# A change to a kernel

A Trainium2 kernel in raw Bass. Each change is traced through the code before it is run; then its result is given, and at the end why.

## The inputs

From the reference program:

~~~python
kernel_name = 'mk_macaron_d1_jaxref_r4_9a4957'
~~~

The reference program's inputs, by name, type and shape:

~~~text
L0_attn_x: float32 [4, 1024, 256]
L0_attn_ln_w: float32 [256]
L0_attn_ln_b: float32 [256]
L0_attn_W_in: float32 [256, 1120]
L0_attn_conv_w: float32 [4, 1, 544]
L0_attn_conv_b: float32 [544]
L0_attn_A_log: float32 [64]
L0_attn_Dp: float32 [64]
L0_attn_dt_bias: float32 [64]
L0_attn_rms_w: float32 [512]
L0_attn_W_out: float32 [512, 256]
L0_ffn_router_w: float32 [8, 256]
L0_ffn_w1: float32 [8, 256, 512]
L0_ffn_w2: float32 [8, 512, 256]
~~~

## The kernel

This version passes the check below. Parts that the changes do not touch are left out, as marked.

~~~python
import math
from contextlib import ExitStack
import concourse.bass as bass
from concourse import mybir
F32, F16, U8 = mybir.dt.float32, mybir.dt.float16, mybir.dt.uint8
U32, I32 = mybir.dt.uint32, mybir.dt.int32
ALU = mybir.AluOpType
ACT = mybir.ActivationFunctionType
AX = mybir.AxisListType
ds = bass.ds
P = 128
B, T, D = 4, 1024, 256
E, HID = 8, 512
QT = P // B
NT = B * T // P
KD, KH = D // P, HID // P
HT = NT // 2
CAP = HT * P + P
TILES = (2 * HT * P + E * (P - 1)) // P
NS = 48
WSCALE = 64.0
# ... lines 22 to 25 left out
DI, DS_, DC, NH = 512, 16, 4, 64
HP = DI // NH
NB = DI // P
C_ID, C_HALF, C_QM, C_IOTA, C_ECAP, C_TAB, C_OCT, C_TOK, C_PAD = range(9)
GT_, NG = 4, 8
HG = NG // 2
PACK, THREE = 8, 3
XIN, YB, HB = 8, 3, 3
ROW = 2 * D + 6
SPARE = TILES - 2 * HT
# ... lines 36 to 42 stand in the diff
ASCALE = 128.0
A_LOG_MAX = 88.0
LOG1P = ((0.4144192636013031, -0.962152361869812, 0.0742628201842308),
# ... lines 46 to 48 left out
C_W = [P, P, QT, E, E, NS, NS, 2 * (NT + 1), 2 * TILES]
C_OFF = [sum(C_W[:i]) for i in range(len(C_W) + 1)]
V_LNW, V_LNB, V_CW, V_CB, V_RMS, V_DTB, V_DP, V_AL = range(8)
V_W = [KD, KD, (NB + 1) * DC, NB + 1, NB, NH, NB, NH]
V_OFF = [sum(V_W[:i]) for i in range(len(V_W) + 1)]
def uses(ring, place):
# ... lines 55 to 73 stand in the diff
            return ctx.enter_context(nc.sbuf_tensor(name, shape, dt))
        def sem(name):
            return ctx.enter_context(nc.semaphore(name))
# ... lines 77 to 83 left out
        X = sb("X", [P, NT * D])
        rw = sb("rw", [P, KD * E])
        cst = sb("cst", [P, C_OFF[-1]])
        cst16 = sb("cst16", [P, 6 * P], F16)
        def const(i, n=None):
            return cst[:, C_OFF[i]:C_OFF[i] + (n or C_W[i])]
# ... lines 90 to 100 left out
        used = [0]
# ... lines 102 to 108 left out
        used[0] = 0
# ... lines 110 to 115 left out
        lg = sb("lg", [P, GT_ * E])
        mx = sb("mx", [P, GT_ * E])
        ix = sb("ix", [P, GT_ * E], U32)
        ixf = sb("ixf", [P, 2 * GT_])
        oh = sb("oh", [P, 2 * GT_ * E])
        ohb = [sb(f"ohb{p}", [P, GT_ * E], F16) for p in range(2)]
        dm = [sb(f"dm{p}", [P, GT_]) for p in range(2)]
        ed = [sb(f"ed{p}", [P, GT_]) for p in range(2)]
        den = sb("den", [P, GT_])
        rk = sb("rk", [P, GT_ * E])
        prod = sb("prod", [P, 2 * GT_ * E])
        counted = [sb(f"counted{p}", [P, E]) for p in range(2)]
        slotf = sb("slotf", [P, 2 * GT_])
        sloti = [sb(f"sloti{p}", [P, 2 * GT_], U32) for p in range(4)]
        didx = sb("didx", [P, NIDX], U32)
        place = [sb(f"place{p}", [P, 3 * NTAKE]) for p in range(2)]
        wts = sb("wts", [P, 2 * NT])
        zrow = sb("zrow", [P, ROW], F16)
        cnt = sb("cnt", [P, E])
        padi = [sb(f"padi{p}", [1, E], I32) for p in range(2)]
        nti = sb("nti", [P, E], I32)
        ntf = sb("ntf", [P, 2 * E])
        cum = sb("cum", [P, E])
        skip = sb("skip", [P, E])
        tabf = [sb(f"tabf{p}", [P, 2 * NS]) for p in range(2)]
        pairf = sb("pairf", [1, NS // THREE])
        tabi = [sb(f"tabi{p}", [1, NS // THREE], I32) for p in range(2)]
        octf = sb("octf", [1, NS + NS // PACK])
        octi = [sb(f"octi{p}", [1, NS // PACK], I32) for p in range(2)]
        used[0] = 0
# ... lines 146 to 159 stand in the diff
        yg = [sb(f"yg{p}", [P, 2 * D]) for p in range(2)]
        st = sb("st", [P, 6 * GT_])
        used[0] = 0
# ... lines 163 to 166 left out
        used[0] = experts_end
        diagD = carve(DI)
        upto = carve(QT * P, F16)
        used[0] = 0
# ... lines 171 to 187 left out
        negA = sb("negA", [P, NH])
# ... lines 189 to 198 left out
        v_ = sb("v_", [P, NH])
        vabs = sb("vabs", [P, NH])
        e_ = sb("e_", [P, NH])
        sq = sb("sq", [P, len(LOG1P) * NH])
        centre = sb("centre", [P, len(LOG1P)])
        q_ = sb("q_", [P, NH])
        a_ = sb("a_", [P, NH])
        dt_ = [sb(f"dt{p}", [P, NH]) for p in range(2)]
# ... lines 207 to 210 left out
        ma = sb("ma", [P, 6 + 2 + 2 + 2 + 2])
        mss = sb("mss", [P, 3])
        s = {}
        def S(name):
            if name not in s:
                s[name] = sem(name)
            return s[name]
        def hold(eng, name):
            eng.sem_inc(S(f"held_{name}"), 1)
        def until(routing, label):
            for at in routing:
                if at == label:
                    return
        def Xk(k):
            return X[:, ds(k * D, D)] if not isinstance(k, int) else X[:, k * D:(k + 1) * D]
        def tail(t):
            return t[:, 2 * D:ROW].bitcast(F32)
        def row(t, k, n):
            return t[:, ds(k * n, n)]
        xv = a["x"].rearrange("b (k t) d -> k b t d", t=QT)
        ov = out.rearrange("b (k t) d -> k b t d", t=QT)
        NCHUNK = E
        def sync_load(sp):
# ... lines 234 to 258 stand in the diff
            return n, w["h"][:, at:at + 512], w["l"][:, at:at + 512], stage[n % NSTAGE][:, j * 512:(j + 1) * 512]
        def split_high(act, k):
            n, hi, lo, raw = weight_part(k)
            act.wait_ge(S(f"stage_in{n % NSTAGE}"), 16 * (n // NSTAGE + 1))
            act.activation(hi, raw, ACT.Copy, scale=WSCALE).then_inc(S("high_done"), 1)
        def split_low(dve, k):
            n, hi, lo, raw = weight_part(k)
            dve.wait_ge(S("high_done"), k + 1)
            m = dve.scalar_tensor_tensor(out=lo, in0=raw, scalar=WSCALE, in1=hi, op0=ALU.mult, op1=ALU.subtract)
# ... lines 268 to 279 stand in the diff
                by_half = rwf[:, :].rearrange("p (c two e) -> p c two e", two=2, e=E)
                dve.scalar_tensor_tensor(out=by_half[:, :, 1], in0=rw[:, :].rearrange("p (c e) -> p c e", e=E), scalar=WSCALE,
                                         in1=by_half[:, :, 0], op0=ALU.mult, op1=ALU.subtract).then_inc(S("rw_low"), 1)
# ... lines 283 to 300 stand in the diff
                dve.wait_ge(S("rstd"), g0 + g + 1)
                for h in range(2):
                    q = 2 * g0 + pair(g, h)
                    for x in range(2):
                        k = g * GT_ + 2 * h + x
                        m = dve.tensor_scalar(xh[q % 4][:, x * D:(x + 1) * D], Xk(k), row(mv, k, 2)[:, 0:1], row(rstd, k, 1),
                                              ALU.subtract, ALU.mult)
                    m.then_inc(S("xh"), 1)
            def low(g):
                d = drow[g % HG].rearrange("p (j c) -> p j c", c=ROW)
                for h in range(2):
                    q = 2 * g0 + pair(g, h)
                    dve.wait_ge(S("hi"), q + 1)
                    dve.tensor_tensor(d[:, 2 * h:2 * h + 2, D:2 * D], xh[q % 4].rearrange("p (j c) -> p j c", c=D),
                                      d[:, 2 * h:2 * h + 2, 0:D], ALU.subtract).then_inc(S("lo"), 1)
            oh4 = oh[:, :].rearrange("p (j two e) -> p j two e", two=2, e=E)
# ... lines 317 to 404 stand in the diff
            stats(1)
            yield ("stats", 1)
            if r:
                dve.wait_ge(S("m_intra"), NT)
            norm(0)
            low(0)
            for g in range(NG):
                if g + 2 < NG:
                    stats(g + 2)
                    yield ("stats", g + 2)
                if g + 1 < NG:
                    norm(g + 1)
                    yield ("norm", g + 1)
                choose(g)
                yield ("choose", g)
                if g + 1 < NG:
                    low(g + 1)
                    yield ("low", g + 1)
                place_rows(g)
# ... lines 424 to 434 stand in the diff
        logit_ps, rank_ps = banks[2][:, 0:GT_ * 2 * E], banks[3][:, 0:(GT_ + 1) * E]
        def route_act(act, r):
            g0 = r * NG
            if r == 0:
                act.wait_ge(S("const_in"), 48)
                by_half = rwf[:, :].rearrange("p (c two e) -> p c two e", two=2, e=E)
                act.activation(by_half[:, :, 0], rw[:, :].rearrange("p (c e) -> p c e", e=E), ACT.Copy, scale=WSCALE)\
                    .then_inc(S("rw_high"), 1)
            def turned_rows(g):
                for h in range(2):
                    q = 2 * g0 + pair(g, h)
# ... lines 446 to 449 left out
            def rows(g):
                d = drow[g % HG].rearrange("p (j c) -> p j c", c=ROW)
                if g0 + g >= HG:
                    act.wait_ge(S(f"scat_{g % HG}"), 16 * 2 * GT_ * ((g0 + g) // HG))
# ... lines 454 to 461 left out
            def ratio(g):
                act.wait_ge(S("dm"), g0 + g + 1)
                act.activation(ed[g % 2][:, :], dm[g % 2][:, :], ACT.Exp, scale=1.0 / WSCALE).then_inc(S("ed"), 1)
# ... lines 465 to 481 left out
        def route_pe(pe, r):
            g0 = r * NG
# ... lines 484 to 486 left out
            def turned_rows(g):
                for h in range(2):
# ... lines 489 to 493 left out
                    for x in range(2):
                        for c in range(2 * KD):
                            at = (2 * h + x) * ROW + c * P
# ... lines 497 to 499 left out
            def logits(g):
                for h in range(2):
                    q = 2 * g0 + pair(g, h)
                    pe.wait_ge(S("xt"), q + 1)
                    if g0 + g:
                        pe.wait_ge(S("ohb"), g0 + g)
# ... lines 506 to 512 left out
            def ranks(g):
                pe.wait_ge(S("ohb"), g0 + g + 1)
                if g0 + g:
                    pe.wait_ge(S("slot"), g0 + g)
# ... lines 517 to 537 left out
        def route_pool(pool, r):
            g0 = r * NG
# ... lines 540 to 542 left out
            def power_of(g):
                pool.wait_ge(S("var"), g0 + g + 1)
                hold(pool, "pool")
                pool.tensor_tensor(row(rstd, g, GT_), row(var, g, GT_), row(mhalf, g, GT_), ALU.pow).then_inc(S("rstd"), 1)
            def spare(p):
                hold(pool, "pool")
                for i in range(SPARE):
                    pool.dma_start(disp[p][E * CAP + i * P:E * CAP + (i + 1) * P, :], zrow[:, :]).then_inc(S(f"spare{p}"), 16)
# ... lines 551 to 553 left out
            if r == 0:
# ... lines 555 to 558 left out
                pool.tensor_copy(tail(zrow)[:, 0:2], const(C_TOK)[:, 2 * NT:]).then_inc(S("zrow_set"), 1)
# ... lines 560 to 562 left out
            for g in range(NG):
                if g + 2 < NG:
                    power_of(g + 2)
                    yield ("power", g + 2)
                pool.wait_ge(S("slot"), g0 + g + 1)
                pool.wait_ge(S("lo"), 2 * g0 + pair(g, 1) + 1)
                pool.wait_ge(S("tok"), g0 + g + 1)
                hold(pool, "pool")
                for i in range(2 * GT_):
                    j = i // 2
                    pool.indirect_dma_start(disp[g // HG], bass.IndirectOffsetOnAxis(ap=sloti[g % HG][:, i:i + 1], axis=0),
                                            drow[g % HG][:, j * ROW:(j + 1) * ROW], None).then_inc(S(f"scat_{g % HG}"), 16)
                    yield ("sent", g, i)
        def pads(eng, q, experts):
            eng.wait_ge(S("zrow_set"), 2)
            eng.wait_ge(S("pad"), q + 1)
# ... lines 579 to 585 stand in the diff
                if t % THREE == 0:
                    words[0] = sp.value_load(tabi[q % 2][0:1, t // THREE:t // THREE + 1], min_val=0, max_val=UNITS ** THREE - 1)
                unit = words[0] >> (UNITS.bit_length() - 1) * (t % THREE)
                if t % THREE < THREE - 1:
                    unit = unit & (UNITS - 1)
                reg = sp.alloc_register(f"row_{q}_{t}")
                sp.reg_add(reg, sp.to_reg(sp.snap(unit * P)), 0)
                return sp.snap(reg, donate=True, min_val=0, max_val=E * CAP + (SPARE - 1) * P)
            for s in range(2 * TILES):
# ... lines 595 to 601 stand in the diff
                    sp.wait_ge(S("padded"), 16 * E * (q + 1))
# ... lines 603 to 608 stand in the diff
                    sp.wait_ge(S("didx"), late * NTAKES + was // NTAKE + 1)
                i = t % XIN
                sp.dma_start(xTh[i].rearrange("p (c t) -> p c t", t=P), disp[p][ds(at, P), 0:2 * D], transpose=True)\
                    .then_inc(S(f"xin_{i}"), 16)
                sp.dma_start(xtail[i], disp[p][ds(at, P), 2 * D:ROW]).then_inc(S(f"xin_{i}"), 16)
                if r and p and LATE <= t < LATE + HT:
# ... lines 615 to 624 stand in the diff
                pool.wait_ge(S("ysb"), n + 1)
                hold(pool, "pool")
                pool.indirect_dma_start(ychosen, bass.IndirectOffsetOnAxis(ap=didx[:, t % NIDX:t % NIDX + 1], axis=0),
# ... lines 628 to 637 stand in the diff
                p, t = s // TILES, s % TILES
                if t == 0:
                    pe.wait_ge(S("table"), 2 * r + p + 1)
                    pe.wait_ge(S("stage_used"), 4 * NCHUNK)
                if t % PACK == 0:
                    w = t // PACK
                    words[p, w] = pe.value_load(octi[p][0:1, w:w + 1], min_val=0, max_val=E ** PACK - 1)
                e = (words[p, t // PACK] >> (3 * (t % PACK))) & (E - 1)
                base[s] = pe.to_reg(pe.snap(e * STEP, min_val=0, max_val=(E - 1) * STEP))
            def places(s, offsets, at):
                regs = [pe.alloc_register(f"w_{r}_{s}_{at}_{o}") for o in offsets]
                for reg, o in zip(regs, offsets):
                    pe.reg_add(reg, base[s], at + o)
                return {o: pe.snap(reg, donate=True, min_val=at + o, max_val=at + o + (E - 1) * STEP,
# ... lines 652 to 682 left out
            for s in range(2 * TILES + 3):
                if s < 2 * TILES:
                    expert(s)
                if 1 <= s <= 2 * TILES:
# ... lines 687 to 689 left out
                if s - 1 in PE_AT:
                    until(routing, PE_AT[s - 1])
        def up_ps(n):
# ... lines 693 to 706 stand in the diff
                if n >= 2 and n % 2 == 0:
                    act.wait_ge(S("hq"), n // 2)
                act.activation(hr[n % 2][:, :], up_ps(n)[:, :], ACT.Relu, scale=1.0 / WSCALE).then_inc(S("hr"), 1)
# ... lines 710 to 717 left out
            def yout(s):
                n = 2 * r * TILES + s
# ... lines 720 to 723 left out
            for s in range(2 * TILES + 2):
                if s < 2 * TILES:
                    relu(s)
                if s >= 2:
# ... lines 728 to 742 stand in the diff
                    dve.wait_ge(S(f"xin_{t % XIN}"), 32 * (t // XIN + 1 + q * uses(XIN, t % XIN)))
                    if q or t >= NIDX:
                        n = (q, t - NIDX) if t >= NIDX else (q - 1, before_tile(NIDX, t))
# ... lines 746 to 761 stand in the diff
                    if n >= 2:
                        dve.wait_ge(S("hl"), n - 1)
                    dve.tensor_tensor(hq[0][:, :], hr[0][:, :], hr[0][:, :], ALU.mult).then_inc(S("hq"), 1)
                    dve.wait_ge(S("hq"), n // 2 + 1)
                else:
                    dve.wait_ge(S("hq_act"), n // 2 + 1)
                dve.wait_ge(S("hh"), n + 1)
# ... lines 769 to 775 stand in the diff
                if t % NTAKE == 1:
# ... lines 777 to 784 stand in the diff
            for p in range(YB):
                eng.wait_ge(S(f"yst_{p}"), 16 * len(range(p, (q + 1) * TILES, YB)))
# ... lines 787 to 790 left out
        def combine_sync(sp):
            all_stored(sp, 3)
            for k in range(HT, NT):
                combine_load(sp, k)
        def combine(dve, k):
            y = yl[k % NYL]
            dve.wait_ge(S(f"yl_{k % NYL}"), 16 * (k // NYL + 1))
            dve.scalar_tensor_tensor(out=Xk(k), in0=y[:, 0:D], scalar=row(wts, 2 * k, 1), in1=Xk(k),
                                     op0=ALU.mult, op1=ALU.add).then_inc(S("xhalf"), 1)
            dve.wait_ge(S("xhalf"), k + 1)
            dve.scalar_tensor_tensor(out=Xk(k), in0=y[:, D:2 * D], scalar=row(wts, 2 * k + 1, 1), in1=Xk(k),
                                     op0=ALU.mult, op1=ALU.add).then_inc(S("yl_used"), 1)
# ... lines 803 to 805 left out
        def store_rows(act, g):
            n = NT // 8
            act.wait_ge(S("yl_used"), n * (g + 1))
            for b in range(B):
                act.dma_start(out[b].rearrange("(k t) d -> t k d", t=QT)[:, g * n:(g + 1) * n, :],
                              X[b * QT:(b + 1) * QT, g * n * D:(g + 1) * n * D].rearrange("t (k d) -> t k d", d=D))\
                    .then_inc(S("stored"), 16)
# ... lines 813 to 829 left out
        def after(eng, name, count):
            if count > 0:
                eng.wait_ge(S(name), count)
# ... lines 833 to 837 left out
        v_ps = banks[0][:, 2 * P:2 * P + NH]
        sums_ps = banks[0][:, 2 * P + NH:2 * P + 3 * NH + NH // 2]
# ... lines 840 to 846 stand in the diff
                dve.memset(centre[:, n:n + 1], c)
            dve.memset(one[:, :], 1.0)
            dve.tensor_copy(rest_of_bias[:, :], vc(V_DTB)[0:1, :]).then_inc(S("m_one"), 1)
            for n in range(3):
# ... lines 851 to 854 left out
                dve.tensor_tensor(rest_of_bias[:, :], rest_of_bias[:, :], part, ALU.subtract).then_inc(S("m_one"), 1)
            dve.tensor_scalar(negA[:, :], vc(V_AL), A_LOG_MAX, None, ALU.min).then_inc(S("m_alog"), 1)
            for j in range(NB):
                dve.tensor_scalar(wo[:, j * D:(j + 1) * D], wo[:, j * D:(j + 1) * D], vc(V_RMS, j, 1), None, ALU.mult)\
                    .then_inc(S("m_wo"), 1)
            for j in range(NB):
                dve.tensor_scalar(diagD[:, j * P:(j + 1) * P], ident, vc(V_DP, j, 1), 0.5, ALU.mult, ALU.mult)\
                    .then_inc(S("m_wo"), 1)
# ... lines 863 to 877 stand in the diff
                dve.wait_ge(S("m_ra"), k + 1)
                after(dve, "m_xm", k)
                dve.tensor_scalar(xn[:, :], Xk(k), ma[:, 6:7], ma[:, 11:12], ALU.subtract, ALU.mult).then_inc(S("m_xn"), 1)
                dve.tensor_scalar(ma[:, 12:13], ma[:, 10:11], 1.0, None, ALU.add).then_inc(S("m_shift"), 1)
                dve.scalar_tensor_tensor(out=ma[:, 13:14], in0=ma[:, 6:7], scalar=-1.0, in1=ma[:, 10:11],
# ... lines 883 to 902 stand in the diff
                dve.wait_ge(S("m_Ub"), k + 1)
                for c in range(DC - 1):
                    for j in range(NB + 1):
# ... lines 906 to 908 left out
                        dve.scalar_tensor_tensor(out=o, in0=taps(p, c, QT)[:, j], scalar=vc(V_CW, j * DC + c, 1), in1=o,
                                                 op0=ALU.mult, op1=ALU.add).then_inc(S("m_tap"), 1)
            def silu(k):
                p = k % 2
                dve.wait_ge(S("m_th"), k + 1)
                dve.scalar_tensor_tensor(out=th[:, :], in0=th[:, :], scalar=1.0, in1=cv[p][:, :],
                                         op0=ALU.add, op1=ALU.mult).then_inc(S("m_si"), 1)
            def masked(k):
                n = B * DS_
                dve.wait_ge(S("m_si"), k + 1)
                dve.tensor_tensor(bm[:, :], th[0:n, NB * P:], const(C_HALF)[0:n, :], ALU.mult).then_inc(S("m_g"), 1)
                dve.tensor_tensor(cm[k % 2][0:n, :], th[n:2 * n, NB * P:], const(C_HALF)[n:2 * n, :], ALU.mult)\
                    .then_inc(S("m_g"), 1)
            def own_batch(k):
                dve.wait_ge(S("m_g"), 2 * (k + 1))
                dve.tensor_reduce(cmc[k % 2][:, :], cm[k % 2][0:B * DS_, :].rearrange("p (b t) -> p t b", b=B),
                                  mybir.AxisListType.X, ALU.add).then_inc(S("m_cmc"), 1)
            def pairs(k):
                dve.wait_ge(S("m_cbp"), k + 1)
                dve.tensor_tensor(cb[k % 2][:, :], cb_ps, const(C_QM), ALU.mult).then_inc(S("m_cb"), 1)
# ... lines 929 to 933 left out
            def gate_in(k):
                dve.wait_ge(S("m_tz"), k + 1)
                dve.scalar_tensor_tensor(out=gz[k % 2][:, :], in0=tz[:, :], scalar=1.0, in1=banks[3][:, :],
                                         op0=ALU.add, op1=ALU.mult).then_inc(S("m_gz"), 1)
# ... lines 938 to 961 left out
            def gate(k):
# ... lines 963 to 965 left out
                dve.tensor_tensor(G[:, :], yi[p][:, :], gz[p][:, :], ALU.mult).then_inc(S("m_G"), 1)
# ... lines 967 to 1001 left out
        def mamba_pool(pool, routing):
# ... lines 1003 to 1006 left out
            def deviation(k):
                pool.wait_ge(S("m_va"), k + 1)
                hold(pool, "pool")
                pool.tensor_tensor(ma[:, 10:12], ma[:, 8:10], mhalf[:, 0:2], ALU.pow).then_inc(S("m_ra"), 1)
# ... lines 1011 to 1019 left out
            def add_out(k):
                pool.wait_ge(S("m_x"), k + 1)
                pool.wait_ge(S("m_xm"), k + 1)
                pool.dma_start(Xk(k), xo[k % 2][:, :], accum_op=ALU.add).then_inc(S("m_xout"), 16)
            def add_carried(k):
                pool.wait_ge(S("m_yd"), k + 1)
                pool.wait_ge(S("m_yi"), k + 1)
                pool.dma_start(yi[k % 2][:, :], yc[:, :], accum_op=ALU.add).then_inc(S("m_car"), 16)
            def add_state(k):
                pool.wait_ge(S("m_hn"), k + 1)
                pool.wait_ge(S("m_Hd"), k + 1)
                pool.dma_start(Hs[:, :], hn[:, :], accum_op=ALU.add).then_inc(S("m_state"), 16)
            def add_turned(k):
# ... lines 1033 to 1035 left out
                pool.dma_start(yi[p][:, :], turned_y[p * P:(p + 1) * P, :], accum_op=ALU.add).then_inc(S("m_sum"), 16)
            def add_choice(k, j):
                pool.wait_ge(S("m_yg"), 2 * k + j + 1)
                after(pool, "m_xsum", 16 * (2 * k + j))
                pool.dma_start(Xk(k), yg[k % 2][:, j * D:(j + 1) * D], accum_op=ALU.add).then_inc(S("m_xsum"), 16)
# ... lines 1041 to 1090 left out
        def mamba_act(act, routing):
            act.wait_ge(S("m_in"), 16 * 6)
            act.wait_ge(S("m_alog"), 2)
            act.activation(negA[:, :], negA[:, :], ACT.Exp).then_inc(S("m_expA"), 1)
            def choices(k):
                p = k % 2
                act.wait_ge(S(f"yg_{p}"), 16 * (k // 2 + 1))
                for j in range(2):
                    act.activation(yg[p][:, j * D:(j + 1) * D], yg[p][:, j * D:(j + 1) * D], ACT.Identity,
                                   scale=row(wts, 2 * k + j, 1)).then_inc(S("m_yg"), 1)
            def sums(k):
                act.wait_ge(S("m_ep"), k + 1)
                after(act, "m_Hd", k)
                act.activation(ee[:, :], sums_ps, ACT.Exp, scale=1.0 / ASCALE).then_inc(S("m_ee"), 1)
# ... lines 1105 to 1122 left out
            def shifted(k):
                act.wait_ge(S("m_shift"), 2 * (k + 1))
                act.activation(Xk(k), Xk(k), ACT.Identity, scale=ma[:, 12:13], bias=ma[:, 13:14]).then_inc(S("m_xm"), 1)
# ... lines 1126 to 1143 left out
            def steps(k):
# ... lines 1145 to 1147 left out
                act.activation(v_[:, :], v_ps, ACT.Copy).then_inc(S("m_v"), 1)
# ... lines 1149 to 1241 left out
        def mamba_pe(pe, routing):
# ... lines 1243 to 1252 left out
            def sums(k):
# ... lines 1254 to 1258 left out
                for r in range(2):
                    rows = slice(r * B * DS_, (r + 1) * B * DS_)
# ... lines 1261 to 1267 left out
            def inter(k):
# ... lines 1269 to 1271 left out
                for r in range(2):
                    rows = slice(r * B * DS_, (r + 1) * B * DS_)
# ... lines 1274 to 1423 left out
        def _(pool):
            routing = route_pool(pool, 0)
            experts_store(pool, 0, routing)
            routing = route_pool(pool, 1)
            mamba_pool(pool, routing)
# ... lines 1429 to 1439 stand in the diff
            routing = route_pe(pe, 0)
            experts_pe(pe, 0, routing)
            routing = route_pe(pe, 1)
# ... lines 1443 to 1468 left out
def kernel(**inputs):
# ... lines 1470 to 1476 left out
    cw = g["attn_conv_w"][:, 0, channels].reshape(DC, NB + 1, P).transpose(2, 1, 0).reshape(P, -1)
    cbias = g["attn_conv_b"][channels].reshape(NB + 1, P).T
    rows = [np.broadcast_to(g[n], (P, NH)) for n in ("attn_dt_bias", "attn_A_log")]
# ... lines 1480 to 1497 left out
~~~

## The check

Each version is built for the chip and then run in the instruction-level simulator with its race detector on. The run must end, and the outputs must be finite and agree with the reference within bounds. A version can fail by a data race, a semaphore race, a deadlock, NaN or inf, wrong values, a read of memory that it has not written, or a refusal by the build. The simulator fills memory that was never written with NaN and refuses most reads of bytes that still belong to an earlier tile. The race detector takes semaphore waits and drains, with what follows from them, as order. Queue order serves between TensorE's matmuls and transposes, except in the row-tile case below; on another engine it does not order a compute instruction's write after an earlier compute instruction's read, whatever the distance. It also counts as data races, when nothing orders them, two engines on one PSUM bank and 32-partition quadrant, reads included; two matmuls from different row tiles of one tiling mode into one bank and quadrant; and two Pool instructions in which different Q7 cores both read or both write the same 16 partitions, the cores being counted from each operand's start partition. A wait on an engine's compute instruction covers its earlier compute instructions. Most reads of SBUF or PSUM bytes last written under another tensor's name are refused, padding included.

## Change 1, to the kernel above

~~~diff
--- before.py
+++ after.py
@@ -36,7 +36,8 @@
 NTAKE = 4
 NTAKES = -(-TILES // NTAKE)
 NIDX, NYL = 20, 8
-NSTAGE = 3
+NSTAGE = 8
+XTH_FREE = 2 * (2 * NSTAGE - 8 + 3)
 ARENA, LAKE = 8984, 8952
 CLAMP = -110.0
 DOWN = 2.0 ** -20
@@ -55,19 +56,14 @@
     return len(range(place, TILES, ring))
 def before_tile(ring, t):
     return t - ring if t >= ring else max(range(t % ring, TILES, ring))
-TABLE_STEPS = 24
 UNITS = 256
 class Chain:
-    def __init__(self, eng, sem, per_tile, before=0):
-        self.eng, self.sem, self.per, self.before = eng, sem, per_tile, before
-    def at(self, tile):
-        self.base, self.n = tile * self.per + self.before * self.per, 0
+    def __init__(self, eng, sem):
+        self.eng, self.sem, self.n = eng, sem, 0
     def link(self, ins):
         self.n += 1
         ins.then_inc(self.sem, 1)
-        self.eng.wait_ge(self.sem, self.base + self.n)
-    def done(self):
-        assert self.n == self.per, (self.n, self.per)
+        self.eng.wait_ge(self.sem, self.n)
 def build(nc, a, out):
     with ExitStack() as ctx:
         def sb(name, shape, dt=F32):
@@ -146,14 +142,13 @@
         xTh = [carve(4 * P, F16) for p in range(XIN)]
         tails = carve(XIN * 3)
         xtail = [tails[:, p * 3:(p + 1) * 3].bitcast(F16) for p in range(XIN)]
-        stage_at = used[0]
         hr = [carve(HID) for p in range(2)]
         hq = [carve(HID) for p in range(2)]
         hh = [carve(HID, F16) for p in range(HB)]
         hl = [carve(HID, F16) for p in range(HB)]
         ysb = [carve(D) for p in range(YB)]
         experts_end = used[0]
-        used[0] = stage_at
+        used[0] = 0
         stage = [carve(1024) for p in range(NSTAGE)]
         used[0] = 0
         yl = [carve(2 * D, of=lake) for p in range(NYL)]
@@ -234,25 +229,26 @@
             sp.dma_start(cst[:, :], a["consts"]).then_inc(S("const_in"), 16)
             sp.dma_start(cst16[:, :], a["consts16"]).then_inc(S("const_in"), 16)
             sp.dma_start(rw[:, :], a["router"].rearrange("(c p) e -> p c e", p=P)).then_inc(S("const_in"), 16)
-            def half_of_x(p):
-                for g in range(p * HG, (p + 1) * HG):
+            def groups_of_x(first, n):
+                for g in range(first, first + n):
                     for b in range(B):
                         sp.dma_start(X[b * QT:(b + 1) * QT, g * GT_ * D:(g + 1) * GT_ * D].rearrange("t (k d) -> t k d", d=D),
                                      a["x"][b].rearrange("(k t) d -> t k d", t=QT)[:, g * GT_:(g + 1) * GT_, :])\
                             .then_inc(S(f"x_in{g}"), 16)
             views = ([a["w1"][e].rearrange("(c p) h -> p c h", p=P) for e in range(E)],
                      [a["w2"][e].rearrange("(c p) d -> p c d", p=P) for e in range(E)])
-            half_of_x(0)
+            groups_of_x(0, HG)
             n = 0
             for v in views:
                 for c in range(NCHUNK):
                     if n == NSTAGE:
-                        half_of_x(1)
+                        groups_of_x(HG, 2)
                     if n >= NSTAGE:
                         sp.wait_ge(S("stage_used"), 2 * (n - NSTAGE + 1))
                     sp.dma_start(stage[n % NSTAGE].rearrange("p (c h) -> p c h", c=v[0].shape[1]), v[c])\
                         .then_inc(S(f"stage_in{n % NSTAGE}"), 16)
                     n += 1
+            groups_of_x(HG + 2, HG - 2)
         def weight_part(k):
             n, j = k // 2, k % 2
             w, at = (w1, w2)[n // NCHUNK], (n % NCHUNK) * 1024 + j * 512
@@ -268,12 +264,8 @@
             m.then_inc(S("stage_used"), 1)
         def pair(g, h):
             return 2 * g + h
-        def route_dve(dve, r):
+        def route_dve(dve, r, chain):
             g0 = r * NG
-            cs = Chain(dve, S("stats_chain"), 2, g0)
-            cc = Chain(dve, S("choose_chain"), 9, g0)
-            cr = Chain(dve, S("rank_chain"), 4, g0)
-            cw = Chain(dve, S("weight_chain"), 2, g0)
             if r == 0:
                 dve.wait_ge(S("const_in"), 48)
                 dve.wait_ge(S("rw_high"), 1)
@@ -283,18 +275,16 @@
             def start_count():
                 dve.tensor_copy(counted[0][:, :], const(C_ECAP)).then_inc(S("counted"), 1)
             def stats(g):
-                cs.at(g)
                 if r == 0:
                     dve.wait_ge(S(f"x_in{g}"), 16 * B)
                 else:
                     dve.wait_ge(S("m_xout"), 16 * GT_ * (g + 1))
                 for j in range(GT_):
                     m = dve.bn_stats(st[:, j * 6:(j + 1) * 6], Xk(g * GT_ + j))
-                cs.link(m)
+                chain.link(m)
                 for j in range(GT_):
                     m = dve.bn_aggr(row(mv, g * GT_ + j, 2), st[:, j * 6:(j + 1) * 6])
-                cs.link(m)
-                cs.done()
+                chain.link(m)
                 v = mv[:, :].rearrange("p (k two) -> p k two", two=2)[:, g * GT_:(g + 1) * GT_, 1]
                 dve.tensor_scalar(row(var, g, GT_), v, EPS, None, ALU.add).then_inc(S("var"), 1)
             def norm(g):
@@ -317,88 +307,79 @@
             rk4 = rk[:, :].rearrange("p (j e) -> p j e", e=E)
             pr4 = prod[:, :].rearrange("p (j two e) -> p j two e", two=2, e=E)
             def choose(g):
-                cc.at(g)
                 dve.wait_ge(S("logit_ps"), 2 * g0 + pair(g, 1) + 1)
-                cc.link(dve.tensor_reduce(lg[:, :].rearrange("p (j e) -> p j e", e=E),
+                chain.link(dve.tensor_reduce(lg[:, :].rearrange("p (j e) -> p j e", e=E),
                                           logit_ps.rearrange("p (j two e) -> p j e two", two=2, e=E), AX.X, ALU.add))
                 for j in range(GT_):
                     m = dve.max(out=row(mx, j, E), in_=row(lg, j, E))
-                cc.link(m)
+                chain.link(m)
                 top = mx[:, :].rearrange("p (j e) -> p j e", e=E)
                 dve.tensor_tensor(dm[g % 2][:, :], top[:, :, 1], top[:, :, 0], ALU.subtract).then_inc(S("dm"), 1)
                 for j in range(GT_):
-                    cc.link(dve.max_index(row(ix, j, E), row(mx, j, E), row(lg, j, E)))
-                cc.link(dve.tensor_copy(ixf[:, :].rearrange("p (j two) -> p j two", two=2),
+                    chain.link(dve.max_index(row(ix, j, E), row(mx, j, E), row(lg, j, E)))
+                chain.link(dve.tensor_copy(ixf[:, :].rearrange("p (j two) -> p j two", two=2),
                                         ix[:, :].rearrange("p (j e) -> p j e", e=E)[:, :, 0:2]))
-                cc.link(dve.tensor_tensor(oh[:, :].rearrange("p (c e) -> p c e", e=E),
+                chain.link(dve.tensor_tensor(oh[:, :].rearrange("p (c e) -> p c e", e=E),
                                           const(C_IOTA).unsqueeze(1).to_broadcast([P, 2 * GT_, E]),
                                           ixf[:, :].unsqueeze(2).to_broadcast([P, 2 * GT_, E]), ALU.is_equal))
-                cc.link(dve.tensor_tensor(ohb[g % 2][:, :].rearrange("p (j e) -> p j e", e=E), oh4[:, :, 0], oh4[:, :, 1],
+                chain.link(dve.tensor_tensor(ohb[g % 2][:, :].rearrange("p (j e) -> p j e", e=E), oh4[:, :, 0], oh4[:, :, 1],
                                           ALU.add))
-                cc.done()
                 dve.sem_inc(S("ohb"), 1)
             def place_rows(g):
-                cr.at(g)
                 p, ranks = g % 2, rank_ps
                 dve.wait_ge(S("rank_ps"), g0 + g + 1)
                 dve.wait_ge(S("counted"), (2 * r + g // HG) * (HG + 1) + g % HG + 1)
-                cr.link(dve.tensor_tensor(rk4, ranks[:, 0:GT_ * E].rearrange("p (j e) -> p j e", e=E),
+                chain.link(dve.tensor_tensor(rk4, ranks[:, 0:GT_ * E].rearrange("p (j e) -> p j e", e=E),
                                           counted[p][:, :].unsqueeze(1).to_broadcast([P, GT_, E]), ALU.add))
                 dve.tensor_tensor(counted[1 - p][:, :], counted[p][:, :], ranks[:, GT_ * E:(GT_ + 1) * E], ALU.add)\
                     .then_inc(S("counted"), 1)
                 for x in range(2):
                     m = dve.tensor_tensor(pr4[:, :, x], oh4[:, :, x], rk4, ALU.mult)
-                cr.link(m)
-                cr.link(dve.tensor_reduce(slotf[:, :], prod[:, :].rearrange("p (c e) -> p c e", e=E), AX.X, ALU.add))
+                chain.link(m)
+                chain.link(dve.tensor_reduce(slotf[:, :], prod[:, :].rearrange("p (c e) -> p c e", e=E), AX.X, ALU.add))
                 if g0 + g >= HG:
                     dve.wait_ge(S(f"scat_{g % HG}"), 16 * 2 * GT_ * ((g0 + g) // HG))
                 first = drow32[g % HG].rearrange("p (j c) -> p j c", c=ROW // 2)[:, :, D + 2]
-                cr.link(dve.tensor_copy(first, ixf[:, :].rearrange("p (j two) -> p j two", two=2)[:, :, 0]))
+                chain.link(dve.tensor_copy(first, ixf[:, :].rearrange("p (j two) -> p j two", two=2)[:, :, 0]))
                 dve.tensor_copy(sloti[g % HG][:, :], slotf[:, :]).then_inc(S("slot"), 1)
-                cr.done()
             def weights_of(g):
                 p = g % 2
-                cw.at(g)
                 dve.wait_ge(S("ed"), g0 + g + 1)
                 wt = wts[:, :].rearrange("p (k two) -> p k two", two=2)[:, g * GT_:(g + 1) * GT_]
-                cw.link(dve.tensor_scalar(den[:, :], ed[p][:, :], 1.0, 2.0 * WSCALE, ALU.add, ALU.mult))
-                cw.link(dve.reciprocal(wt[:, :, 0], den[:, :]))
+                chain.link(dve.tensor_scalar(den[:, :], ed[p][:, :], 1.0, 2.0 * WSCALE, ALU.add, ALU.mult))
+                chain.link(dve.reciprocal(wt[:, :, 0], den[:, :]))
                 dve.tensor_tensor(wt[:, :, 1], wt[:, :, 0], ed[p][:, :], ALU.mult).then_inc(S("wts"), 1)
-                cw.done()
             def table(p):
                 q = 2 * r + p
                 dve.wait_ge(S("counted"), (q + 1) * (HG + 1))
-                c2 = Chain(dve, S("table_chain"), TABLE_STEPS, q)
-                c2.at(0)
-                c2.link(dve.tensor_tensor(cnt[:, :], counted[0][:, :], const(C_ECAP), ALU.subtract))
+                chain.link(dve.tensor_tensor(cnt[:, :], counted[0][:, :], const(C_ECAP), ALU.subtract))
                 dve.tensor_copy(padi[p][:, :], counted[0][0:1, :]).then_inc(S("pad"), 1)
-                c2.link(dve.tensor_scalar(ntf[:, 0:E], cnt[:, :], float(P - 1), None, ALU.add))
-                c2.link(dve.tensor_copy(nti[:, :], ntf[:, 0:E]))
-                c2.link(dve.tensor_scalar(nti[:, :], nti[:, :], int(math.log2(P)), None, ALU.arith_shift_right))
-                c2.link(dve.tensor_copy(ntf[:, 0:E], nti[:, :]))
-                c2.link(dve.tensor_copy(cum[:, 0:1], ntf[:, 0:1]))
+                chain.link(dve.tensor_scalar(ntf[:, 0:E], cnt[:, :], float(P - 1), None, ALU.add))
+                chain.link(dve.tensor_copy(nti[:, :], ntf[:, 0:E]))
+                chain.link(dve.tensor_scalar(nti[:, :], nti[:, :], int(math.log2(P)), None, ALU.arith_shift_right))
+                chain.link(dve.tensor_copy(ntf[:, 0:E], nti[:, :]))
+                chain.link(dve.tensor_copy(cum[:, 0:1], ntf[:, 0:1]))
                 for e in range(1, E):
-                    c2.link(dve.tensor_tensor(cum[:, e:e + 1], cum[:, e - 1:e], ntf[:, e:e + 1], ALU.add))
+                    chain.link(dve.tensor_tensor(cum[:, e:e + 1], cum[:, e - 1:e], ntf[:, e:e + 1], ALU.add))
                 yield ("table", p, 0)
-                c2.link(dve.tensor_scalar(skip[:, :], ntf[:, 0:E], -1.0, float(CAP // P), ALU.mult, ALU.add))
+                chain.link(dve.tensor_scalar(skip[:, :], ntf[:, 0:E], -1.0, float(CAP // P), ALU.mult, ALU.add))
                 pv = past[:, :].rearrange("o (t e) -> o t e", e=E)
-                c2.link(dve.tensor_tensor(pv, const(C_TAB).unsqueeze(2).to_broadcast([P, NS, E]),
+                chain.link(dve.tensor_tensor(pv, const(C_TAB).unsqueeze(2).to_broadcast([P, NS, E]),
                                           cum[:, :].unsqueeze(1).to_broadcast([P, NS, E]), ALU.is_ge))
-                c2.link(dve.tensor_reduce(tabf[p][:, 0:NS], pv[:, :, 0:E - 1], AX.X, ALU.add))
-                c2.link(dve.tensor_tensor(pv, pv, skip[:, :].unsqueeze(1).to_broadcast([P, NS, E]), ALU.mult))
+                chain.link(dve.tensor_reduce(tabf[p][:, 0:NS], pv[:, :, 0:E - 1], AX.X, ALU.add))
+                chain.link(dve.tensor_tensor(pv, pv, skip[:, :].unsqueeze(1).to_broadcast([P, NS, E]), ALU.mult))
                 yield ("table", p, 1)
-                c2.link(dve.tensor_reduce(tabf[p][:, NS:2 * NS], pv, AX.X, ALU.add))
-                c2.link(dve.tensor_tensor(tabf[p][:, NS:2 * NS], const(C_TAB), tabf[p][:, NS:2 * NS], ALU.add))
+                chain.link(dve.tensor_reduce(tabf[p][:, NS:2 * NS], pv, AX.X, ALU.add))
+                chain.link(dve.tensor_tensor(tabf[p][:, NS:2 * NS], const(C_TAB), tabf[p][:, NS:2 * NS], ALU.add))
                 units = tabf[p][0:1, NS:2 * NS].rearrange("o (w three) -> o w three", three=THREE)
-                c2.link(dve.scalar_tensor_tensor(out=pairf[:, :], in0=units[:, :, 2], scalar=float(UNITS), in1=units[:, :, 1],
+                chain.link(dve.scalar_tensor_tensor(out=pairf[:, :], in0=units[:, :, 2], scalar=float(UNITS), in1=units[:, :, 1],
                                                  op0=ALU.mult, op1=ALU.add))
-                c2.link(dve.scalar_tensor_tensor(out=tabi[p][:, :], in0=pairf[:, :], scalar=float(UNITS), in1=units[:, :, 0],
+                chain.link(dve.scalar_tensor_tensor(out=tabi[p][:, :], in0=pairf[:, :], scalar=float(UNITS), in1=units[:, :, 0],
                                                  op0=ALU.mult, op1=ALU.add))
-                c2.link(dve.tensor_tensor(octf[:, 0:NS], tabf[p][0:1, 0:NS], cst[0:1, C_OFF[C_OCT]:C_OFF[C_OCT] + NS], ALU.mult))
-                c2.link(dve.tensor_reduce(octf[:, NS:], octf[:, 0:NS].rearrange("o (w j) -> o w j", j=PACK), AX.X, ALU.add))
-                c2.link(dve.tensor_copy(octi[p][:, :], octf[:, NS:]))
+                chain.link(dve.tensor_tensor(octf[:, 0:NS], tabf[p][0:1, 0:NS], cst[0:1, C_OFF[C_OCT]:C_OFF[C_OCT] + NS], ALU.mult))
+                chain.link(dve.tensor_reduce(octf[:, NS:], octf[:, 0:NS].rearrange("o (w j) -> o w j", j=PACK), AX.X, ALU.add))
+                chain.link(dve.tensor_copy(octi[p][:, :], octf[:, NS:]))
                 dve.sem_inc(S("table"), 1)
-                c2.done()
                 yield ("table", p, 2)
             start_count()
             stats(0)
@@ -424,11 +405,12 @@
                 if g:
                     weights_of(g - 1)
                 yield ("place", g)
+                if g % HG == HG - 1:
+                    yield from table(g // HG)
                 if r == 0 and g < HG:
                     for k in range(g * 8, g * 8 + 8):
                         split_low(dve, k)
-                if g % HG == HG - 1:
-                    yield from table(g // HG)
+                    yield ("split", g)
                 if g == HG - 1:
                     start_count()
             weights_of(NG - 1)
@@ -579,7 +561,7 @@
             for e in experts:
                 at = eng.value_load(padi[q % 2][0:1, e:e + 1], min_val=0, max_val=(E - 1) * CAP + HT * P)
                 eng.dma_start(disp[q % 2][ds(at, P), :], zrow[:, :]).then_inc(S("padded"), 16)
-        LATE = 14
+        LATE = 18
         def experts_sync(sp, r):
             words = {}
             def first_row(q, t):
@@ -595,7 +577,8 @@
                 p, t = s // TILES, s % TILES
                 q, n = 2 * r + p, 2 * r * TILES + s
                 if t == 0:
-                    pads(sp, q, range(0, E, 2))
+                    if p == 0:
+                        pads(sp, q, range(0, E, 2))
                     sp.wait_ge(S("table"), q + 1)
                 at = first_row(q, t)
                 if t == 0:
@@ -603,6 +586,8 @@
                     sp.wait_ge(S(f"spare{p}"), 16 * SPARE)
                     for j in range(HG):
                         sp.wait_ge(S(f"scat_{j}"), 16 * 2 * GT_ * (q + 1))
+                    if n == 0:
+                        sp.wait_ge(S("stage_used"), XTH_FREE)
                 if p or t >= XIN:
                     late, was = (q, t - XIN) if t >= XIN else (q - 1, before_tile(XIN, t))
                     sp.wait_ge(S("up"), late * TILES + was + 1)
@@ -615,10 +600,10 @@
                     if t == LATE:
                         all_stored(sp, 2)
                     combine_load(sp, t - LATE)
-        POOL_AT = {t: ("sent", 5 + (t - 3) // (2 * GT_), (t - 3) % (2 * GT_)) for t in range(3, 3 + 3 * 2 * GT_)}
+        SEND_AT = {HG: 5, HG + 1: 12, HG + 2: 19, HG + 3: 25}
+        POOL_AT = {at + i: ("sent", g, i) for g, at in SEND_AT.items() for i in range(2 * GT_)}
         def experts_store(pool, r, routing):
-            until(routing, ("sent", HG, 2 * GT_ - 1))
-            until(routing, ("power", NG - 1))
+            until(routing, ("sent", HG - 1, 2 * GT_ - 1))
             for s in range(2 * TILES):
                 q, t, n = 2 * r + s // TILES, s % TILES, 2 * r * TILES + s
                 pool.wait_ge(S("didx"), q * NTAKES + t // NTAKE + 1)
@@ -628,10 +613,10 @@
                                         ysb[n % YB][:, :], None).then_inc(S(f"yst_{n % YB}"), 16)
                 if s in POOL_AT:
                     until(routing, POOL_AT[s])
-        PE_AT = {0: ("turned", 5), 2: ("logits", 5), 5: ("ranks", 5), 6: ("turned", 6), 8: ("logits", 6), 12: ("ranks", 6),
-                 13: ("turned", 7), 15: ("logits", 7), 19: ("ranks", 7)}
+        PE_AT = {3: ("ranks", 4), 5: ("turned", 5), 7: ("logits", 5), 10: ("ranks", 5), 12: ("turned", 6), 13: ("logits", 6),
+                 16: ("ranks", 6), 18: ("turned", 7), 19: ("logits", 7), 22: ("ranks", 7)}
         def experts_pe(pe, r, routing):
-            until(routing, ("ranks", HG))
+            until(routing, ("logits", HG))
             words = {}
             base = {}
             def expert(s):
@@ -693,14 +678,13 @@
             return banks[6 + n % 2]
         def down_ps(n):
             return banks[4 + n % 2][:, 0:D]
-        ACT_AT = {0: ("turned", 5), 2: ("rows", 6), 4: ("ratio", 5), 6: ("turned", 6), 9: ("rows", 7), 11: ("ratio", 6),
-                  13: ("turned", 7), 18: ("ratio", 7)}
-        PADS_AT = 24
+        ACT_AT = {1: ("rows", 5), 2: ("ratio", 4), 6: ("turned", 5), 8: ("rows", 6), 9: ("ratio", 5), 13: ("turned", 6),
+                  14: ("rows", 7), 15: ("ratio", 6), 19: ("turned", 7), 21: ("ratio", 7)}
+        PADS_AT = 27
         def experts_act(act, r, routing):
             until(routing, ("ratio", HG - 1))
             until(routing, ("turned", HG))
             pads(act, 2 * r, range(1, E, 2))
-            until(routing, ("ratio", HG))
             def relu(s):
                 n = 2 * r * TILES + s
                 act.wait_ge(S("up"), n + 1)
@@ -728,15 +712,15 @@
                     yout(s - 2)
                 if s in ACT_AT:
                     until(routing, ACT_AT[s])
-                if s == PADS_AT:
-                    pads(act, 2 * r + 1, range(1, E, 2))
+                if PADS_AT <= s < PADS_AT + E:
+                    pads(act, 2 * r + 1, [s - PADS_AT])
                 if r and s >= TILES + LATE + 8 and (s - TILES - LATE - 8) % 5 == 0 and (s - TILES - LATE - 8) // 5 < 4:
                     store_rows(act, (s - TILES - LATE - 8) // 5)
-        DVE_AT = {0: ("stats", 7), 1: ("norm", 6), 3: ("choose", 5), 4: ("low", 6), 5: ("place", 5), 8: ("norm", 7),
-                  10: ("choose", 6), 11: ("low", 7), 12: ("place", 6), 17: ("choose", 7), 19: ("place", 7),
-                  20: ("table", 1, 0), 21: ("table", 1, 1), 22: ("table", 1, 2), 23: None}
-        def experts_dve(dve, r, routing):
-            ct = Chain(dve, S("place"), 3)
+        DVE_AT = {0: ("norm", 5), 1: ("choose", 4), 3: ("low", 5), 4: ("place", 4), 6: ("stats", 7), 7: ("norm", 6),
+                  8: ("choose", 5), 10: ("low", 6), 11: ("place", 5), 13: ("norm", 7), 14: ("choose", 6), 16: ("low", 7),
+                  17: ("place", 6), 20: ("choose", 7), 22: ("place", 7), 23: ("table", 1, 0), 24: ("table", 1, 1),
+                  25: ("table", 1, 2), 26: None}
+        def experts_dve(dve, r, routing, chain):
             def take(q, t0):
                 w = min(NTAKE, TILES - t0)
                 for t in range(t0, t0 + w):
@@ -746,16 +730,14 @@
                         n = n[0] * TILES + n[1]
                         dve.wait_ge(S(f"yst_{n % YB}"), 16 * (n // YB + 1))
                 b = q * NTAKES + t0 // NTAKE
-                ct.at(b)
                 x = tails.rearrange("p (s c) -> p s c", c=3)[:, t0 % XIN:t0 % XIN + w]
                 pl = place[b % 2]
                 other, at, pad = pl[:, 0:w], pl[:, NTAKE:NTAKE + w], pl[:, 2 * NTAKE:2 * NTAKE + w]
                 s = q % 2 * TILES + t0
-                ct.link(dve.tensor_tensor(other, x[:, :, 2], tabf[q % 2][:, t0:t0 + w], ALU.not_equal))
-                ct.link(dve.tensor_tensor(at, x[:, :, 0], other, ALU.add))
-                ct.link(dve.tensor_tensor(pad, x[:, :, 1], const(C_PAD)[:, s:s + w], ALU.mult))
+                chain.link(dve.tensor_tensor(other, x[:, :, 2], tabf[q % 2][:, t0:t0 + w], ALU.not_equal))
+                chain.link(dve.tensor_tensor(at, x[:, :, 0], other, ALU.add))
+                chain.link(dve.tensor_tensor(pad, x[:, :, 1], const(C_PAD)[:, s:s + w], ALU.mult))
                 dve.tensor_tensor(didx[:, t0 % NIDX:t0 % NIDX + w], at, pad, ALU.add).then_inc(S("didx"), 1)
-                ct.done()
             def low(n):
                 dve.wait_ge(S("hr"), n + 1)
                 if n % 2 == 0:
@@ -769,7 +751,7 @@
                 if n >= HB:
                     dve.wait_ge(S("down"), n - HB + 1)
                 dve.tensor_tensor(hl[n % HB][:, :], hq[n % 2][:, :], hh[n % HB][:, :], ALU.subtract).then_inc(S("hl"), 1)
-            until(routing, ("place", HG))
+            until(routing, ("split", HG - 1) if r == 0 else ("table", 0, 2))
             for s in range(2 * TILES):
                 q, t = 2 * r + s // TILES, s % TILES
                 low(2 * r * TILES + s)
@@ -777,8 +759,8 @@
                     take(q, t - 1)
                 if s in DVE_AT:
                     until(routing, DVE_AT[s])
-                if r and TILES + LATE - 4 <= s < TILES + LATE - 4 + HT:
-                    combine(dve, s - (TILES + LATE - 4))
+                if r and TILES + LATE - 2 <= s < TILES + LATE - 2 + HT:
+                    combine(dve, s - (TILES + LATE - 2))
         def chosen(k):
             return ychosen[ds(k * (2 * P), 2 * P), :].rearrange("(p j) d -> p (j d)", j=2)
         def all_stored(eng, q):
@@ -840,7 +822,7 @@
         cb_ps, bt_ps = banks[2][:, P:P + QT], banks[2][:, P + QT:P + QT + B * DS_]
         def by_heads(g):
             return R[:, :].rearrange("p (h t) -> p h t", t=QT)[:, :, g * TG:(g + 1) * TG]
-        def mamba_dve(dve, routing):
+        def mamba_dve(dve, routing, chain):
             dve.wait_ge(S("m_in"), 16 * 6)
             dve.memset(Hs[:, :], 0.0).then_inc(S("m_alog"), 1)
             for n, (_, c, _) in enumerate(LOG1P):
@@ -863,15 +845,11 @@
             dve.wait_ge(S("m_expA"), 1)
             dve.tensor_scalar(negA[:, :], negA[:, :], -1.0, None, ALU.mult).then_inc(S("m_negA"), 1)
             dve.wait_ge(S("m_negA"), 1)
-            ca = Chain(dve, S("m_chain_a"), 2)
-            cb_ = Chain(dve, S("m_chain_b"), len(LOG1P) + 3)
             def stats(k):
-                ca.at(k)
                 dve.wait_ge(S("m_xsum"), 32 * (k + 1))
-                ca.link(dve.bn_stats(ma[:, 0:6], Xk(k)))
+                chain.link(dve.bn_stats(ma[:, 0:6], Xk(k)))
                 hold(dve, "dve")
-                ca.link(dve.bn_aggr(ma[:, 6:8], ma[:, 0:6]))
-                ca.done()
+                chain.link(dve.bn_aggr(ma[:, 6:8], ma[:, 0:6]))
                 dve.tensor_scalar(ma[:, 8:9], ma[:, 7:8], EPS, None, ALU.add)
                 dve.tensor_scalar(ma[:, 9:10], ma[:, 7:8], 1.0 + EPS, EPS * EPS, ALU.mult, ALU.add).then_inc(S("m_va"), 1)
             def norm(k):
@@ -883,20 +861,18 @@
                                          op0=ALU.mult, op1=ALU.mult).then_inc(S("m_shift"), 1)
             def steps(k):
                 p = k % 2
-                cb_.at(k)
                 for n, (_, _, c) in enumerate(LOG1P):
                     dve.wait_ge(S("m_e"), len(LOG1P) * k + n + 1)
-                    cb_.link(dve.scalar_tensor_tensor(out=q_[:, :], in0=sq[:, n * NH:(n + 1) * NH], scalar=c,
+                    chain.link(dve.scalar_tensor_tensor(out=q_[:, :], in0=sq[:, n * NH:(n + 1) * NH], scalar=c,
                                                       in1=q_[:, :] if n else e_[:, :], op0=ALU.add, op1=ALU.mult))
-                cb_.link(dve.scalar_tensor_tensor(out=dt_[p][:, :], in0=v_[:, :], scalar=0.0, in1=q_[:, :], op0=ALU.max, op1=ALU.add))
-                cb_.link(dve.scalar_tensor_tensor(out=a_[:, :], in0=dt_[p][:, :], scalar=DOWN, in1=negA[:, :],
+                chain.link(dve.scalar_tensor_tensor(out=dt_[p][:, :], in0=v_[:, :], scalar=0.0, in1=q_[:, :], op0=ALU.max, op1=ALU.add))
+                chain.link(dve.scalar_tensor_tensor(out=a_[:, :], in0=dt_[p][:, :], scalar=DOWN, in1=negA[:, :],
                                                   op0=ALU.mult, op1=ALU.mult))
-                cb_.link(dve.tensor_scalar(a_[:, :], a_[:, :], CLAMP * DOWN, ASCALE / DOWN, ALU.max, ALU.mult))
+                chain.link(dve.tensor_scalar(a_[:, :], a_[:, :], CLAMP * DOWN, ASCALE / DOWN, ALU.max, ALU.mult))
                 high, rest = a16[p][:, 0:NH], a16[p][:, NH:2 * NH]
                 dve.tensor_copy(high, a_[:, :]).then_inc(S("m_a"), 1)
                 dve.wait_ge(S("m_a"), 2 * k + 1)
                 dve.tensor_tensor(rest, a_[:, :], high, ALU.subtract).then_inc(S("m_a"), 1)
-                cb_.done()
             def conv(k):
                 p = k % 2
                 dve.wait_ge(S("m_U"), k + 1)
@@ -1429,11 +1405,12 @@
             experts_store(pool, 1, routing)
         @block.vector
         def _(dve):
-            routing = route_dve(dve, 0)
-            experts_dve(dve, 0, routing)
-            routing = route_dve(dve, 1)
-            mamba_dve(dve, routing)
-            experts_dve(dve, 1, routing)
+            chain = Chain(dve, S("chain"))
+            routing = route_dve(dve, 0, chain)
+            experts_dve(dve, 0, routing, chain)
+            routing = route_dve(dve, 1, chain)
+            mamba_dve(dve, routing, chain)
+            experts_dve(dve, 1, routing, chain)
             combine_dve(dve)
         @block.tensor
         def _(pe):
~~~

### Trace

1. Inventory, in diff order.
- Constants: NSTAGE 3→8, new XTH_FREE; TABLE_STEPS removed.
- `Chain`: one running counter on semaphore `chain`, shared by all DVE users.
- `stage` moves from `stage_at` to arena offset 0.
- `sync_load`: x groups 4,5 at n==8, groups 6,7 after the weights.
- `route_dve`: chain links renamed; `table` before `split_low`; new yield `("split", g)`.
- LATE 14→18.
- `experts_sync`: pads only for p==0, new `stage_used` wait at n==0.
- Pool, PE, ACT and DVE schedules reshuffled; routing prologues shortened; PADS_AT 27, one expert per step.
- `combine` offset moves from LATE-4 to LATE-2.
- `mamba_dve` uses the shared chain.

2. Numbers. QT = 32 and NT = 4*1024/128 = 32, so HT = 16. TILES = (4096 + 1016)//128 = 39, so 2*TILES = 78 and SPARE = 7.

3. Space of `stage`: 8*1024 = 8192 words from 0, against ARENA 8984. Fits by 792 words.

4. Does `stage` at 0 collide with `xTh`? `xTh` is 8*256 words = 0..2047 (stages 0 and 1), and `tails` is 2048..2071 (stage 2). The last chunks in those stages are 8, 9 and 10. Chunk 10 is k = 20, 21, so its release is `stage_used` = 22, and XTH_FREE = 2*(16-8+3) = 22. `split_low` waits `high_done`, so the ACT reads are covered as well. The line `sp.wait_ge(S("stage_used"), XTH_FREE)` closes it.

5. `hr` to `ysb` span 2072..6423 (stages 2 to 6). They are written only after an `up`, and PE waits `S("stage_used"), 4*NCHUNK` = 32, which is 16 chunks times 2. Closed. `diagD` and `upto` start at 6424, under stages 6 and 7. The DVE writes `diagD` in `mamba_dve`, long after. The load of `upto` is left out.

6. Does the load order hang? Chunks 0..7 go without waiting. Groups 4,5 follow, needed by stats(4) at g=2 and stats(5) at g=3. Chunk 15 waits `stage_used` 16, reached by the splits of g=0 and g=1, which need only groups 0..3. Groups 6,7 follow; stats(6) runs at g=4. No cycle.

7. Shared chain: every link increments and immediately waits for the running count on the DVE alone. Increments and waits share one order, so nothing else can meet a wait. The removed `done()` only asserted.

8. Generator labels. For r=0, g=3 the order is place 3, table 0 parts, split 3, so `("split", HG-1)` is the last of them; for r=1 `("table", 0, 2)` ends g=3. DVE_AT follows the generator order: norm 5, choose 4, low 5, place 4, stats 7, norm 6, and on to table 1. The PE and ACT tables keep the order ranks, turned, logits and rows, ratio, turned.

9. POOL_AT has key collisions: group 4 takes 5..12, group 5 12..19, group 6 19..26, group 7 25..32. Later entries overwrite, so key 12 is ("sent",5,0); `until` passes through ("sent",4,7) first. Targets stay monotone. Harmless.

10. Does Pool now supply `rstd` too late? power(7) runs when g=5 begins, at Pool s=12, behind `pool.wait_ge(S("ysb"), n + 1)` with 13. ysb 12 comes from ACT s=14, after relu(14). norm(7) sits at DVE s=13, after low(13). relu(14) shows `wait_ge(S("hq"), 7)`, which is low(12). If relu(14) also waited for hq 14, there would be a cycle. But the explicit wait for `hq` n//2 would then be redundant, which suggests `hh` is made from `hr`; those lines are left out. On the printed lines no cycle forms. For norm(6) at DVE s=7, Pool s=5 needs ACT s=7, whose relu(7) needs nothing after low(6).

11. Ranks: PE does ranks(4) after up(3) and needs choose(4), at DVE s=1. place(4) at DVE s=4 needs it, and up(4) follows on PE. place(7) at DVE s=22 needs ranks(7), after up(22) and down(20); both are available. Closed.

12. Pads of q=1: ACT steps 27..34 cover experts 0..7, eight increments of 16. `pad` for q=1 comes from DVE s=23. Sync needs `padded` 256 at s=39, and ACT s=34 depends only on earlier tiles. The q=1 increments lie behind relu(27), hence behind sync's wait for 128, so there is no semaphore mix.

13. LATE = 18 at the loads: `LATE <= t < LATE + HT` gives t = 18..33, inside 39. Combines run at DVE s = 55..70, inside 78. At s=55 the DVE needs the load issued at sync s=57, which waits up(49) and its `didx`. Both are earlier, so sync can run ahead.

14. LATE at the stores. The ACT loop is `for s in range(2 * TILES + 2)`, so s = 0..79. The store line is `if r and s >= TILES + LATE + 8 and (s - TILES - LATE - 8) % 5 == 0 and (s - TILES - LATE - 8) // 5 < 4`. With LATE = 14 the hits were 61, 66, 71, 76, four stores. With LATE = 18 the start is 39+18+8 = 65 and the hits are 65, 70, 75, 80. Step 80 is never reached.

15. Consequence: `store_rows(act, 3)` is not issued by this loop. It covers k = 12..15 of X in all four batches. Does another line issue it? The ACT tail after `store_rows` is left out but unchanged by the diff. In the passing version the loop already issued g = 0..3, with a literal `< 4`, so the tail most naturally issues 4..7. Nothing printed shifts that start to 3.

16. How does it show? Each `store_rows` adds 16*B = 64 to `stored`. Eight groups give 512, seven give 448. A closing wait for all of them would never pass; without one, the output rows of group 3 stay unwritten and hold NaN. The final wait is among the left-out lines. A raw kernel must learn that its output DMAs have landed, and the Trainium skill's DMA page makes the full semaphore count the sign that the data has arrived, so a final wait on `stored` is the likelier form.

17. Weighing. The arena overlap, the weight order, the pads and the reshuffled routing close on printed lines, apart from the unseen parts noted. The one definite fault is the store at s = 80, outside range(80), on every schedule. The forecast is a run that never ends at the wait for `stored`, with NaN in the unwritten rows as the second possibility.

Verdict before the run: it deadlocks (chance of passing: 12 in 100).

### Result

The version deadlocked.

~~~text
DeadlockException: Deadlock detected!
simulate(): machine quiescent with 5 timeline(s) still parked — deadlock:
  Core 0: ACT is stuck at I-36182 (UnconditionalBranch, just after kernel.py:792): stored (Sem225) is 448 and must be >= 512. Everything found on this core that adds to it has run; ACT I-8697 (DMACopy, kernel.py:792) is the last in program order.
  Core 0: PE is stuck at I-36189 (EventSemaphore, just after kernel.py:665): barrier_Pool_Activation_PE_DVE_SP_release (Sem97) is 0 and must be >= 1. PL I-36196 (EventSemaphore) would add 4, but comes 1 instruction after I-36195, where PL is stuck.
  Core 0: PL is stuck at I-36195 (EventSemaphore, just after kernel.py:612): barrier_Pool_Activation_PE_DVE_SP_gather (Sem96) is 3 and must be >= 4. ACT I-36186 (Drain, just after kernel.py:792) would add 1, but comes 1 instruction after I-36182, where ACT is stuck.
  Core 0: DVE is stuck at I-36191 (EventSemaphore, just after kernel.py:783): barrier_Pool_Activation_PE_DVE_SP_release (Sem97) is 0 and must be >= 1. PL I-36196 (EventSemaphore) would add 4, but comes 1 instruction after I-36195, where PL is stuck.
  Core 0: SP is stuck at I-36193 (EventSemaphore, just after kernel.py:772): barrier_Pool_Activation_PE_DVE_SP_release (Sem97) is 0 and must be >= 1. PL I-36196 (EventSemaphore) would add 4, but comes 1 instruction after I-36195, where PL is stuck.
~~~

## Trying a fix

Steps 14 to 16 found it: ACT is the engine parked, with `stored` at 448, seven groups of 64, against 512. The missing 64 belong to `store_rows(act, 3)`, due at step 80. Starting the stores one step earlier puts that call inside the loop and keeps LATE at 18.

~~~diff
--- before.py
+++ after.py
@@ -715,6 +715,6 @@
                 if PADS_AT <= s < PADS_AT + E:
                     pads(act, 2 * r + 1, [s - PADS_AT])
-                if r and s >= TILES + LATE + 8 and (s - TILES - LATE - 8) % 5 == 0 and (s - TILES - LATE - 8) // 5 < 4:
-                    store_rows(act, (s - TILES - LATE - 8) // 5)
+                if r and s >= TILES + LATE + 7 and (s - TILES - LATE - 7) % 5 == 0 and (s - TILES - LATE - 7) // 5 < 4:
+                    store_rows(act, (s - TILES - LATE - 7) // 5)
         DVE_AT = {0: ("norm", 5), 1: ("choose", 4), 3: ("low", 5), 4: ("place", 4), 6: ("stats", 7), 7: ("norm", 6),
                   8: ("choose", 5), 10: ("low", 6), 11: ("place", 5), 13: ("norm", 7), 14: ("choose", 6), 16: ("low", 7),
~~~

The hits become 64, 69, 74 and 79, all inside `range(80)`, so `stored` can reach 512. The groups wait for combines at DVE steps 58, 62, 66 and 70, each at least six steps behind ACT, so no cycle should form. Pads and combines already end inside their loops. The remaining risk is a race or wrong values that the deadlock hid, most likely around the enlarged `stage` and the left-out arena users. Chance of passing: 81 in 100.

The patched version passed the check.

The run confirms that with hits at 64, 69, 74 and 79 the wait for `stored` is met; the feared hidden race or wrong values did not show. The patched version was not run on a chip. It cures the fault: the missing group is issued and no wait is loosened. It gives up one step between combine and store. The last hit is the loop's last step, so a larger `LATE` would lose a store again.

## Why change 1 failed

The rule comes from the code and the message: a wait cannot pass when too few increments are issued. `LATE = 14` protected the unchanged store line before, since its last hit, 76, lay inside the loop. A chip would hang as well; the Trainium skill's page on debugging hangs names unsatisfiable semaphore waits as a usual cause. Not run on a chip.

The trace in hindsight. The forecast before the first run was right. Step 14 decided it by listing the store steps against the loop bound, and step 16 worked out the counts that the run reported. Steps 15 and 16 guessed at left-out lines: that the tail stores the other four groups and that a final wait asks for all of `stored`. The message settles the wait and its total, and fits the guess about the tail. Step 10 left open a cycle through `rstd` and `hq`; the run reached the closing barrier, so no such cycle formed. The patched version keeps the arena overlap, shared chain, load order and routing schedules, and the check found no fault in them.

To carry over. When a constant that offsets work scheduled inside a loop, or the loop's bound, changes, list the trip numbers of every use, last one included, against the bound, and compare the increments actually issued with what the final wait asks for.
